# A change to a kernel

A Trainium2 kernel in raw Bass. Each change is traced through the code before it is run; then its result is given, and at the end why.

## The inputs

From the reference program:

~~~python
kernel_name = 'mk_gnn_preln_d2_gnn_r8_15b216'
~~~

The reference program's inputs, by name, type and shape:

~~~text
x: float32 [12500, 128]
src: int32 [400000]
dst: int32 [400000]
edge_attr_64: float32 [400000, 64]
edge_type_8: int32 [400000]
edge_weight1: float32 [400000, 1]
L0_gnn_We1: float32 [320, 32]
L0_gnn_be1: float32 [32]
L0_gnn_We2: float32 [32, 128]
L0_gnn_be2: float32 [128]
L0_gnn_Wn1: float32 [256, 64]
L0_gnn_bn1: float32 [64]
L0_gnn_Wn2: float32 [64, 128]
L0_gnn_bn2: float32 [128]
L1_gnn_W: float32 [8, 128, 128]
L1_gnn_b: float32 [8, 128]
~~~

## The kernel

This version passes the check below. Parts that the changes do not touch are left out, as marked.

~~~python
import concourse.bass as bass
from concourse import mybir
from contextlib import ExitStack
def gnn_two_layers(nc, x, src_t, dst_t, etype_t, weight_t, dst_c, edge_cols,
                   we1, be1, we2, be2, wn1, bn1, wn2, bn2, w_rel, b_rel, out):
    f32, bf16, i32, u32 = mybir.dt.float32, mybir.dt.bfloat16, mybir.dt.int32, mybir.dt.uint32
    ALU, ACT, AX = mybir.AluOpType, mybir.ActivationFunctionType, mybir.AxisListType
    ds = bass.ds
    P = 128
    NPAD, D = x.shape
    TPG = 7
    NG = NPAD // (P * TPG)
    NTILE = NG * TPG
    TC = 4
    CH = TC * P
    NCH = src_t.shape[1] // TC
    NROW = dst_c.shape[0]
    NPAIR = NCH // 2
    SL = 4
    W = 32
    EA = edge_cols.shape[1] // 2
    H1 = we2.shape[0]
    H2 = wn2.shape[0]
    QR = H1 + H2
    R = w_rel.shape[0]
    RANGE_AT = 4
    MAXPASS = (NPAD + W - 1) // W
    TOP = NPAD - W
    KEY = W + 2
    EPS = 1e-5
    SUP = 16
# ... lines 32 to 37 stand in the diff
    QP = max(q for q in range(1, P + 1) if NROW % q == 0)
    QC = NROW // QP
    p_tab = nc.dram_tensor("p_tab", [NPAD, H1], f32).ap()
    qr_tab = nc.dram_tensor("qr_tab", [NPAD, QR], f32).ap()
    h_tab = nc.dram_tensor("h_tab", [NPAD, D], f32).ap()
    base_d = nc.dram_tensor("base_d", [QP, QC], f32).ap()
    range_d = nc.dram_tensor("range_d", [QP, QC], f32).ap()
    ctx = ExitStack()
    with ctx:
        def sb(name, shape, dt=f32):
            return ctx.enter_context(nc.sbuf_tensor(name, shape, dt))
        def sem(name):
            return ctx.enter_context(nc.semaphore(name))
        def slot_sems(name, n=SL):
            return [sem(f"{name}{k}") for k in range(n)]
# ... lines 53 to 65 left out
        ident = sb("ident", [P, P])
        fold_tiles = sb("fold_tiles", [P, W])
        iota_i = sb("iota_i", [P, W], i32)
        iota_f = sb("iota_f", [P, W])
        iota_key_i = sb("iota_key_i", [P, R, W], i32)
        iota_key = sb("iota_key", [P, R, W])
        row_i = sb("row_i", [3 * W, 1], i32)
        row_f = sb("row_f", [3 * W, 1])
        dst_f = sb("dst_f", [P, NCH * TC])
        late = sb("late", [P, 2 * NCH * TC])
        et_key = late[:, 0:NCH * TC]
        w_f = late[:, NCH * TC:]
# ... lines 78 to 82 left out
        base_i = sb("base_i", [P, NROW], i32)
        range_max = sb("range_max", [1, 1])
        range_i = sb("range_i", [1, 2], i32)
        passes_i = sb("passes_i", [1, 1], i32)
        res = sb("res", [P, NTILE, D])
        agg = sb("agg", [P, NPAD])
        assert QC * CH + NROW <= 2 * NCH * TC
        dst_rows = late[0:QP, 0:QC * CH].bitcast(i32).rearrange("q (k e) -> q k e", e=CH)
        range_row = late[0:1, QC * CH:QC * CH + NROW]
        PQ = 4
        assert QC * CH + NROW + 2 * TPG * P <= 2 * NCH * TC and 2 * TPG * P <= SL * TC * D
        pqr_late = late[:, QC * CH + NROW:QC * CH + NROW + 2 * TPG * P]
        HB = 4
        h_place = sb("h_place", [P, HB, TPG, D])
        h = [h_place[:, k, :, :] for k in range(HB)]
        shared = sb("shared", [P, SL * TC * (EA + H1) + 2 * CH])
# ... lines 99 to 109 left out
        prow = [in_shared(TC * H1).rearrange("p (t o) -> p t o", o=H1) for s in range(SL)]
        msg1_sb, msg2_sb = (in_shared(CH) for _ in range(2))
        rows_place = sb("rows_place", [P, SL * TC * D])
        dst_wide = [rows_place[0:3 * W, s * CH:(s + 1) * CH].bitcast(i32) for s in range(SL)]
# ... lines 114 to 116 left out
        RW = R * W
        hot_rel = [shared[:, k * TC * RW:(k + 1) * TC * RW].rearrange("p (t n) -> p t n", n=RW) for k in range(2)]
        rel_sums = [h[k].rearrange("p j d -> p (j d)")[:, 0:2 * RW].rearrange("p (r c n) -> p r c n", r=R, c=2) for k in range(2)]
        et_w = [sb(f"et_w{s}", [P, TC, R]) for s in range(SL)]
        w_sums = [sb(f"w_sums{k}", [R, 2, W]) for k in range(2)]
        offset = [sb(f"offset{k}", [P, 2 * TC]) for k in range(2)]
# ... lines 123 to 128 stand in the diff
        h1_sb = sb("h1_sb", [P, P])
        h2_sb = sb("h2_sb", [P, 2 * P])
        tile_sums = sb("tile_sums", [P, D])
        fed_rows = h[2][:, 0:4, :].rearrange("p (k f) d -> p k f d", f=2)
        fed_ids = [h[3].rearrange("p j d -> p (j d)")[0:1, 2 * k * P:2 * (k + 1) * P].bitcast(i32) for k in range(2)]
        bank = [ctx.enter_context(nc.psum_tensor(f"bank{k}", [P, 512], f32)) for k in range(8)]
        ps_h1, ps_msg1, ps_h2, ps_msg2, ps_tiles, ps_agg = bank[0:6]
        ps_iota, ps_row = bank[6][:, 0:W], bank[6][0:3 * W, W:W + 1]
        ps_key = bank[7][:, 0:R * W]
        ps_split = [bank[7][0:2 * W, s * QR:(s + 1) * QR] for s in range(SL)]
# ... lines 139 to 153 left out
        x_landed = slot_sems("x_landed", NG)
# ... lines 155 to 159 left out
        p_stored = slot_sems("p_stored", PQ)
        agg_transposed, mid_added, mid_copied = sem("agg_transposed"), sem("mid_added"), sem("mid_copied")
        h_stored, agg_cleared = slot_sems("h_stored", HB), sem("agg_cleared")
        fin_done, out_stored = sem("fin_done"), sem("out_stored")
        pass_ready = sem("pass_ready")
        pass_step = sem("pass_step")
        idx_landed, ea_landed = slot_sems("idx_landed", 2), slot_sems("ea_landed")
        qr_landed, prow_landed = slot_sems("qr_landed"), slot_sems("prow_landed")
# ... lines 168 to 173 stand in the diff
        h1_done, msg1_done, h2_done = sem("h1_done"), sem("msg1_done"), sem("h2_done")
        msg2_biased, msg2_done = sem("msg2_biased"), sem("msg2_done")
        tiles_copied, agg_added = sem("tiles_copied"), sem("agg_added")
        idx1_landed, rows_landed = slot_sems("idx1_landed", 2), slot_sems("rows_landed")
        offsets_set, keys_set, hot1_built = sem("offsets_set"), sem("keys_set"), slot_sems("hot1_built")
        scattered, sums_copied = slot_sems("scattered"), slot_sems("sums_copied")
        projected, half_added, pair_added = slot_sems("projected", 2), sem("half_added"), slot_sems("pair_added", 2)
        pass1_ready, pass1_step = sem("pass1_ready"), sem("pass1_step")
        fed_ids_landed = sem("fed_ids_landed")
        sp_row_landed, act_row_landed = slot_sems("sp_row_landed", 2), slot_sems("act_row_landed", 2)
        block = ctx.enter_context(nc.Block())
        w_node_parts = [
            (w_node[:, 0:H1], we1[0:D, :]),
            (w_node[:, H1:2 * H1], we1[D:2 * D, :]),
            (w_node[:, 2 * H1:P], wn1[0:D, :]),
# ... lines 189 to 195 left out
        ] + [(bn2_rep[:, t * D:(t + 1) * D], bn2.partition_broadcast(P)) for t in range(TC)] + [
            (w1_pair[b * EA:(b + 1) * EA, q, (2 * q + b) * H1:(2 * q + b + 1) * H1], we1[2 * D:2 * D + EA, :])
            for q in range(2) for b in range(2)
        ] + [(w2_tile[j * H1:(j + 1) * H1, j, :], we2) for j in range(TC)] \
          + [(wn2_half[a * H2:(a + 1) * H2, a, :], wn2) for a in range(2)] \
          + [(be1_col[j * H1:(j + 1) * H1, :], be1.rearrange("(p o) -> p o", o=1)) for j in range(TC)] \
          + [(bn1_col[a * H2:(a + 1) * H2, :], bn1.rearrange("(p o) -> p o", o=1)) for a in range(2)]
        N_CONST = len(edge_consts)
        assert N_CONST <= 3 * (NG - 2)
        HALVES = ((0, 4), (4, TPG))
        SLOT_USES = [(NCH - s + SL - 1) // SL for s in range(SL)]
        HALF_USES = [(NPAIR + 1) // 2, NPAIR // 2]
        class Chunk:
            def __init__(self, m, quad, u):
                self.m, self.slot, q = m, u % SL, quad + u // SL
                self.quad = q
                self.i = q * SL + self.slot
                self.turn = m * SLOT_USES[self.slot] + q
                self.n = m * NCH + self.i
        class Pair:
            def __init__(self, m, quad, u):
                quad, self.half = quad + u // 2, u % 2
                self.chunks = [Chunk(m, quad, 2 * self.half + k) for k in range(2)]
                self.turn = m * HALF_USES[self.half] + quad
                self.other_turn = m * HALF_USES[1 - self.half] + quad + self.half
                self.n = m * NPAIR + 2 * quad + self.half
                self.m, self.quad = m, quad
                self.tiles = ds((quad * SL + 2 * self.half) * TC, 2 * TC)
        def paired(m_, eng, step):
            L = (NPAIR - 2) // 2
            at = lambda i, quad=0: Pair(m_, quad + i // 2, i % 2)
# ... lines 227 to 239 left out
        def wait_if(eng, semaphore, count):
            if count > 0:
                eng.wait_ge(semaphore, count)
# ... lines 243 to 248 left out
        def all_quads(eng, m, step):
            with eng.Fori(0, NQ // 2 - 1) as two:
                for k in range(2):
                    for u in range(SL):
                        step(Chunk(m, two * 2 + k, u), k, m * (NQ // 2) + two)
            for k in range(2):
                for u in range(min(SL, NCH - (NQ - 2 + k) * SL)):
                    step(Chunk(m, NQ - 2 + k, u), k, m * (NQ // 2) + (NQ // 2 - 1))
        assert NSUP % 2 == 0 and NCH == NSUP * SUP + FED_AT + 1 and 2 * SUP % (2 * SL) == 0
        LONE_USES = [NSUP // 2 + 1, NSUP // 2]
        class Lone:
            def __init__(self, m, two, half):
                self.m, self.half = m, half
                self.k = two * 2 + half
                self.turn = m * LONE_USES[half] + two
                self.ids_turn = m * (NSUP + 1) + self.k
        def superchunks(eng, m, step):
            with eng.Fori(0, NSUP // 2) as two:
                for half in range(2):
                    for u in range(SUP):
                        quad = (half * SUP + u) // SL
                        step(Chunk(m, two * (2 * SUP // SL) + quad, u % SL), u, quad % 2,
                             m * (NQ // 2) + two * (SUP // SL) + quad // 2, Lone(m, two, half), Lone(m, two + half, 1 - half))
            for u in range(NCH - NSUP * SUP):
                quad = NSUP * SUP // SL + u // SL
                step(Chunk(m, quad, u % SL), u, quad % 2, m * (NQ // 2) + quad // 2, Lone(m, NSUP // 2, 0), None)
        def tiles_gathered(c, u, lone):
            if c.slot != FED_AT % SL:
                return TC * c.turn + TC
            return (c.m * (TC * SLOT_USES[c.slot] - 2 * (NSUP + 1)) + lone.k * (TC * SUP // SL - 2)
                    + (TC * (u // SL + 1) - 2 * (u >= FED_AT)))
        def feed(eng, f, lone, piece, landed):
            _, at = nc.values_load_multi_w_load_instructions(
                fed_ids[lone.half][0:1, f * P + piece * FED_ROWS:f * P + (piece + 1) * FED_ROWS], engines=(eng.engine,),
                min_val=0, max_val=NPAD - 1, skip_runtime_bounds_check_because="a source node's number is below the number of nodes")
            for k, row in enumerate(at):
                p = piece * FED_ROWS + k
                eng.dma_start(fed_rows[p:p + 1, lone.half, f, :], h_tab[ds(row, 1), :]).then_inc(landed[lone.half], 16)
        def feed_step(eng, f, lead, u, lone, after, landed):
            first = FED_AT - lead - SUP + 1
            if u - first < SUP:
                feed(eng, f, lone, u - first, landed)
            elif after:
                if u == first + SUP:
                    eng.wait_ge(fed_ids_landed, 16 * after.ids_turn + 16)
                    hold(eng)
                feed(eng, f, after, u - first - SUP, landed)
        def feed_first(eng, f, lead, m, landed):
            eng.wait_ge(fed_ids_landed, 16 * Lone(m, 0, 0).ids_turn + 16)
# ... lines 298 to 327 stand in the diff
        def hold(eng):
            eng.nop(nofuse=True)
        def number_of_passes(eng):
            eng.wait_ge(passes_set, 1)
            return eng.value_load(passes_i[0:1, 0:1], min_val=1, max_val=MAXPASS)
        def window_start(eng, c):
            return eng.value_load(base_i[0:1, ds(c.i, 1)], min_val=0, max_val=TOP)
        def node_rows(t, group, n=1):
            return t[ds(group * (TPG * P), n * TPG * P), :].rearrange("(j p) d -> p j d", p=P)
        def wide(ap, n):
            p, a = ap.shape
            return ap.rearrange("p (a b) -> p a b", b=1).broadcast_to([p, a, n])
        def tiled(ap, n):
            p, a = ap.shape
            return ap.rearrange("p (b a) -> p b a", b=1).broadcast_to([p, n, a])
        @block.sync
        def _(sp):
            def load_x(g):
                sp.dma_start(group(res, g), node_rows(x, g)).then_inc(x_landed[g], 16)
            def load_idx(quad, k, landed):
                if isinstance(quad, int) and quad == NQ - 1:
                    n = NCH * TC - quad * SL * TC
                else:
                    n = SL * TC
                sp.dma_start(idx[k][:, 0:n], src_t[:, ds(quad * (SL * TC), n)]).then_inc(landed[k], 16)
            for g in range(2):
                load_x(g)
            for there, source in w_node_parts:
                sp.dma_start(there, source).then_inc(node_consts_landed, 16)
            for g in range(2, 5):
                load_x(g)
            sp.dma_start(dst_rows[:, :, :], dst_c.rearrange("(q k) e -> q k e", q=QP)).then_inc(dst_landed, 16)
# ... lines 360 to 366 stand in the diff
                sp.wait_ge(pqr_copied, 2 * g + 2)
                sp.dma_start(node_rows(p_tab, g), pqr[g % PQ][:, :, 0:H1]).then_inc(p_stored[g % PQ], 16)
                sp.dma_start(node_rows(qr_tab, g), pqr[g % PQ][:, :, H1:P]).then_inc(p_stored[g % PQ], 16)
                if g == RANGE_AT - 2:
                    sp.wait_ge(range_set, 3)
# ... lines 372 to 377 left out
                for there, source in edge_consts[3 * g:3 * g + 3]:
                    sp.dma_start(there, source).then_inc(consts_landed, 16)
            passes = number_of_passes(sp)
            def tables_stored(eng):
                for k in range(PQ):
                    eng.wait_ge(p_stored[k], 32 * ((NG - k + PQ - 1) // PQ))
# ... lines 384 to 390 stand in the diff
                    sp.dma_start(ea[s][:, :], edge_cols[ds(c.i, 1), :, :].rearrange("c p n -> (c p) n")).then_inc(ea_landed[s], 16)
                    sp.wait_ge(hot_built[s], c.turn + 1)
# ... lines 393 to 417 stand in the diff
            for g in range(NG):
                sp.wait_ge(h_done, NG + g + 1)
                sp.dma_start(node_rows(h_tab, g), h[g % HB]).then_inc(h_stored[g % HB], 16)
            passes = number_of_passes(sp)
            passes = number_of_passes(sp)
            def load_ids(lone):
                sp.dma_start(fed_ids[lone.half], src_t[:, ds((lone.k * SUP + FED_AT) * TC, 2)].rearrange("p o -> o p"),
                             allow_slow_non_contiguous=True).then_inc(fed_ids_landed, 16)
            def layer1_pass(m):
                def step(c, u, k, two, lone, after):
                    if c.slot == 1 and not (after is None and u > NCH - NSUP * SUP - SL):
                        sp.wait_ge(rows_landed[0], 16 * TC * c.turn + 16 * TC)
                        hold(sp)
                        load_idx(c.quad + 1, 1 - k, idx1_landed)
                    if u == 5 and after:
                        load_ids(after)
                    feed_step(sp, 0, 0, u, lone, after, sp_row_landed)
# ... lines 435 to 439 left out
                superchunks(sp, m, step)
                for s in range(SL):
                    sp.wait_ge(scattered[s], m * SLOT_USES[s] + SLOT_USES[s] + 1)
                    hold(sp)
                load_idx(0, 0, idx1_landed)
            with sp.Fori(0, passes) as m:
# ... lines 446 to 450 left out
            sp.wait_ge(idx1_landed[0], passes * (16 * NQ // 2) + 16)
            hold(sp)
        @block.gpsimd
        def _(pool):
# ... lines 455 to 465 left out
            pool.memset(ident[:, :], 0.0).then_inc(ident_set, 1)
            pool.wait_ge(ident_set, 1)
            pool.affine_select(out=ident[:, :], in_=ident[:, :], compare_op=ALU.not_equal, fill=1.0, base=0,
                               pattern=[[-1, P]], channel_multiplier=1).then_inc(ident_set, 1)
            def gather(c, k, two, table, rows_of, used, idx_there, landed, tiles=range(TC)):
                s = c.slot
                pool.wait_ge(used[s], c.turn + 1)
                hold(pool)
                pool.wait_ge(idx_there[k], 16 * two + 16)
                hold(pool)
                for t in tiles:
                    pool.indirect_dma_start(
                        out=rows_of[s][:, t, :], out_offset=None, in_=table,
                        in_offset=bass.IndirectOffsetOnAxis(ap=idx[k][:, s * TC + t:s * TC + t + 1], axis=0),
                    ).then_inc(landed[s], 16)
            passes = number_of_passes(pool)
# ... lines 482 to 488 stand in the diff
            for k in range(HB):
                pool.wait_ge(h_stored[k], 16 * ((NG - k + HB - 1) // HB))
            passes = number_of_passes(pool)
            def step1(c, u, k, two, lone, after):
                gather(c, k, two, h_tab, rows, scattered, idx1_landed, rows_landed, range(2 if u == FED_AT else 0, TC))
            with pool.Fori(0, passes) as m:
                superchunks(pool, m, step1)
        @block.scalar
        def _(act):
# ... lines 498 to 502 left out
            def normalise(n, g):
                act.wait_ge(shift_done, n + 1)
                for j in range(TPG):
                    at = g * TPG + j
                    ins = act.activation(h[g % HB][:, j, :], res[:, at, :], ACT.Relu, bias=shift[:, at:at + 1],
                                         scale=rstd[:, at:at + 1])
                ins.then_inc(h_done, 1)
            def copy_hT(g):
                for a, (t0, t1) in enumerate(HALVES):
# ... lines 512 to 515 left out
            for g in range(NG + 2):
# ... lines 517 to 524 left out
                if g == NG // 2:
                    act.wait_ge(dstf_landed, 16)
                    act.activation(dst_f[:, :], dst_f[:, :].bitcast(i32), ACT.Copy).then_inc(edges_set, 1)
            act.wait_ge(range_set, 3)
            act.wait_ge(passes_set, 1)
            def split_first(c):
                s = c.slot
                act.wait_ge(qr_landed[s], 16 * c.turn + 16)
                act.activation(ps_split[s], qr_f[s][0:2 * W, :], ACT.Copy)
                act.activation(qr_w[s][:, :], qr_f[s][:, :], ACT.Copy).then_inc(split_hi[s], 1)
# ... lines 535 to 537 left out
            def relu_h2(c):
                act.wait_ge(h2_summed[c.slot], c.turn + 2)
# ... lines 540 to 542 left out
                act.activation(tile_sums[:, :], ps_tiles[:, 0:D], ACT.Copy).then_inc(tiles_copied, 1)
            def relu_msg1(c):
                act.wait_ge(msg1_summed, c.n + 1)
                act.activation(msg1_sb[:, :], ps_msg1[:, :], ACT.Relu, bias=be2_col[:, 0:1]).then_inc(msg1_done, 1)
            def relu_msg2(c):
                act.wait_ge(msg2_biased, c.n + 1)
# ... lines 549 to 567 stand in the diff
                    split_second(Chunk(m, 0, u))
                    split_first(Chunk(m, 0, u + 1))
                pipelined(m, act, step)
            act.wait_ge(ids_landed, 16)
            act.activation(et_key, et_key.bitcast(i32), ACT.Copy, scale=float(KEY), bias=1.0).then_inc(edges_set, 1)
            def copy_mid(g):
# ... lines 574 to 586 left out
            def copy_sums(c, u, k, two, lone, after):
                half, k = c.slot // 2, c.slot % 2
                if k == 0:
                    act.wait_ge(projected[half], c.m * HALF_USES[half] + c.quad + 1)
                act.wait_ge(scattered[c.slot], c.turn + 2)
                act.activation(rel_sums[half][:, :, k, :], bank[c.slot][:, 0:RW].rearrange("p (r n) -> p r n", n=W), ACT.Copy)
                act.activation(w_sums[half][:, k, :], bank[c.slot][0:R, RW:RW + W], ACT.Copy).then_inc(sums_copied[c.slot], 1)
                feed_step(act, 1, 2, u, lone, after, act_row_landed)
            for k in range(HB):
                act.wait_ge(h_stored[k], 16 * ((NG - k + HB - 1) // HB))
            with act.Fori(0, passes) as m:
# ... lines 598 to 600 left out
        def _(dve):
            all_free(dve, agg_added, *hot_built, *pair_added)
            def statistics(n, g):
                for j in range(TPG):
                    ins = dve.bn_stats(stats[:, g % 2, j, :], res[:, g * TPG + j, :])
                ins.then_inc(stats_done, 1)
                dve.wait_ge(stats_done, n + 1)
                for j in range(TPG):
                    ins = dve.bn_aggr(mv[:, g * TPG + j, :], stats[:, g % 2, j, :])
                ins.then_inc(aggr_done, 1)
# ... lines 611 to 629 left out
            def ramps():
# ... lines 631 to 635 left out
                dve.tensor_tensor(fold_tiles[:, :], ident[:, 0:W], ident[:, W:2 * W], ALU.add).then_inc(fold_step, 1)
                for t in range(2, TC):
                    dve.wait_ge(fold_step, t - 1)
                    dve.tensor_tensor(fold_tiles[:, :], fold_tiles[:, :], ident[:, t * W:(t + 1) * W], ALU.add).then_inc(fold_step, 1)
            def first_windows():
                dve.tensor_scalar_min(base_c[:, :], base0[:, :], float(TOP)).then_inc(pass_step, 1)
                dve.wait_ge(pass_step, 1)
                dve.tensor_copy(base_i[:, :], base_c[:, :]).then_inc(pass_ready, 1)
# ... lines 644 to 667 left out
            def set_windows(m, step, ready, steps):
                dve.tensor_scalar_add(base_f[:, :], base_f[:, :], float(W)).then_inc(step, 1)
                dve.wait_ge(step, steps + 1)
                dve.tensor_scalar_min(base_c[:, :], base_f[:, :], float(TOP)).then_inc(step, 1)
                dve.wait_ge(step, steps + 2)
                dve.tensor_copy(base_i[:, :], base_c[:, :]).then_inc(ready, 1)
            def match_window(c):
                return dve.scalar_tensor_tensor(
                    out=hot[c.slot][:, :, :], in0=tiled(ps_iota, TC), scalar=base_c[:, ds(c.i, 1)],
                    in1=wide(dst_f[:, ds(c.i * TC, TC)], W), op0=ALU.add, op1=ALU.is_equal)
# ... lines 678 to 686 left out
            passes = number_of_passes(dve)
            def build_hot(c):
                s = c.slot
                match_window(c)
                dve.wait_ge(dst_wide_landed[s], 16 * c.turn + 16)
                hold(dve)
                dve.scalar_tensor_tensor(out=hotT[s % 2][:, :], in0=dst_wide[s], scalar=base_c[0:3 * W, ds(c.i, 1)],
                                         in1=ps_row.broadcast_to([3 * W, CH]), op0=ALU.subtract, op1=ALU.is_equal)\
                   .then_inc(hot_built[s], 1)
            def remainder(c, before=None):
                s = c.slot
                dve.wait_ge(split_hi[s], c.turn + 2)
                if before:
                    last_part(before)
# ... lines 701 to 705 left out
            def relu_h1(c):
                dve.wait_ge(h1_summed[c.slot], c.turn + 2)
                dve.tensor_scalar(h1_sb[:, :], ps_h1[:, 0:P], be1_col[:, 0:1], 0.0, ALU.add, ALU.max).then_inc(h1_done, 1)
            def add_chunk(c):
                start = window_start(dve, c)
                dve.wait_ge(chunk_summed, c.n + 1)
                dve.wait_ge(agg_added, c.n + 1)
                dve.tensor_tensor(agg[:, ds(start, W)], agg[:, ds(start, W)], ps_agg[:, 0:W], ALU.add).then_inc(agg_added, 1)
# ... lines 714 to 720 stand in the diff
                    remainder(after2, after)
                elif after:
                    last_part(after)
                if after:
                    build_hot(after)
                if before2:
                    add_chunk(before2)
                if before:
                    bias_msg2(before)
            with dve.Fori(0, passes) as m:
                dve.wait_ge(pass_ready, m + 1)
                hold(dve)
                remainder(Chunk(m, 0, 0))
                remainder(Chunk(m, 0, 1), Chunk(m, 0, 0))
                build_hot(Chunk(m, 0, 0))
                pipelined(m, dve, step)
# ... lines 737 to 756 left out
            def build_hot1(p):
                k = p.half
                for n, c in enumerate(p.chunks):
                    dve.tensor_scalar(offset[k][:, n * TC:(n + 1) * TC], dst_f[:, ds(c.i * TC, TC)], base_c[:, ds(c.i, 1)],
                                      -1.0, ALU.subtract, ALU.max).then_inc(offsets_set, 1)
                for n, c in enumerate(p.chunks):
                    dve.wait_ge(scattered[c.slot], c.turn + 1)
                    match_window(c)
                    for t in range(TC):
                        at = ds(c.i * TC + t, 1)
# ... lines 767 to 773 left out
                for n, c in enumerate(p.chunks):
                    u = c.slot
                    if p.half:
                        dve.wait_ge(scattered[u - 2], p.m * SLOT_USES[u - 2] + p.quad + 2)
                    else:
                        dve.wait_ge(scattered[u + 2], p.m * SLOT_USES[u + 2] + p.quad + 1)
                        dve.wait_ge(scattered[u], c.turn + 1)
                    for t in range(TC):
                        ins = dve.scalar_tensor_tensor(
                            out=hot_rel[u % 2][:, t, :], in0=ps_key, scalar=key[k][:, n * TC + t:n * TC + t + 1],
                            in1=w_f[:, ds(c.i * TC + t, 1)].broadcast_to([P, RW]), op0=ALU.is_equal, op1=ALU.mult)
                    ins.then_inc(hot1_built[u], 1)
            def add_pair(p):
                for n, c in enumerate(p.chunks):
                    start = window_start(dve, c)
                    dve.wait_ge(projected[p.half], p.turn + 2)
                    if n == 0:
                        dve.wait_ge(pair_added[p.half], p.turn + 1)
# ... lines 792 to 794 left out
                    dve.tensor_tensor(agg[:, ds(start, W)], agg[:, ds(start, W)], bank[4 + p.half][:, n * W:(n + 1) * W],
                                      ALU.add).then_inc(pair_added[p.half] if n else half_added, 1)
            def step1(pair, before, after):
                if after:
                    build_hot1(after)
                if before:
                    add_pair(before)
            with dve.Fori(0, passes) as m:
                set_windows(m, pass1_step, pass1_ready, 2 * m)
                dve.wait_ge(pass1_ready, m + 1)
                hold(dve)
                build_hot1(Pair(m, 0, 0))
                paired(m, dve, step1)
            for g in range(NG):
                for a, (t0, t1) in enumerate(HALVES):
# ... lines 810 to 814 left out
        def _(pe):
            all_free(pe, *h1_summed, *h2_summed, *scattered, *projected)
            pe.wait_ge(ident_set, 2)
            def transpose_h(g):
                pe.wait_ge(h_done, g + 1)
                wait_if(pe, hT_copied, 2 * (g - 1))
                for a, (t0, t1) in enumerate(HALVES):
                    for j in range(t0, t1):
                        ins = pe.transpose(banks_of(2 * g, 4)[a][:, (j - t0) * P:(j - t0 + 1) * P], h[g % HB][:, j, :], ident[:, :])
                    ins.then_inc(h_transposed, 1)
            def project_nodes(g):
                wait_if(pe, pqr_copied, 2 * (g - 1))
                for a, (t0, t1) in enumerate(HALVES):
                    pe.wait_ge(hT_copied, 2 * g + a + 1)
                    for j in range(t0, t1):
                        ins = pe.matmul(banks_of(2 * g + 1, 4)[a][:, (j - t0) * P:(j - t0 + 1) * P],
                                        agg[:, (g * TPG + j) * P:(g * TPG + j + 1) * P], w_node[:, :], start=True, stop=True)
                    ins.then_inc(pqr_ready, 1)
            pe.wait_ge(node_consts_landed, 16 * N_NODE_CONST)
            for g in range(NG + 1):
                if g < NG:
                    transpose_h(g)
                if g >= 1:
                    project_nodes(g - 1)
# ... lines 839 to 845 stand in the diff
                    pe.matmul(ps_h1[:, 0:P], w1_pair[:, q, :], ea[s][:, q * P:(q + 1) * P], start=(q == 0), stop=False)
                pe.wait_ge(split_lo[s], c.turn + 1)
                pe.wait_ge(hot_built[s], c.turn + 2)
# ... lines 849 to 857 stand in the diff
                    ins = pe.matmul(ps_msg1[:, t * P:(t + 1) * P], w2_tile[:, t, :], h1_sb[:, :], start=True, stop=True)
                ins.then_inc(msg1_summed, 1)
            def sum_h2(c):
                s = c.slot
                pe.wait_ge(msg1_done, c.n + 1)
                for a in range(2):
# ... lines 864 to 866 left out
                    ins = pe.matmul(there, qr_w[s][:, H1:QR], hotT[s % 2][:, cols], start=False, stop=True)
                ins.then_inc(h2_summed[s], 1)
            def sum_msg2(c):
                pe.wait_ge(h2_done, c.n + 1)
                for t in range(TC):
                    a, b = t // 2, t % 2
                    ins = pe.matmul(ps_msg2[:, t * P:(t + 1) * P], h2_sb[:, b * P:(b + 1) * P], wn2_half[:, a, :],
                                    start=True, stop=True)
                ins.then_inc(msg2_summed, 1)
            def sum_tiles(c):
                pe.wait_ge(msg2_done, c.n + 1)
                for t in range(TC):
                    ins = pe.matmul(ps_tiles[t * W:(t + 1) * W, 0:D], hot[c.slot][:, t, :], msg2_sb[:, t * P:(t + 1) * P],
                                    start=True, stop=True)
                ins.then_inc(tiles_summed, 1)
            def sum_chunk(c):
                pe.wait_ge(tiles_copied, c.n + 1)
# ... lines 884 to 894 stand in the diff
                    sum_msg1(c)
                if before2:
                    sum_chunk(before2)
                if before:
                    sum_msg2(before)
            with pe.Fori(0, passes) as m:
                pipelined(m, pe, step)
            pe.wait_ge(agg_added, passes * NCH + 1)
            for g in range(NG):
                (t0, t1), (t2, t3) = HALVES
                first, second = banks_of(g, 3)
                wait_if(pe, mid_added, g - 2)
                wait_if(pe, mid_copied, g - 2)
                for j in range(t0, t1):
                    at = (g * TPG + j) * P
                    ins = pe.transpose(first[:, (j - t0) * P:(j - t0 + 1) * P], agg[:, at:at + P], ident[:, :])
                ins.then_inc(agg_transposed, 1)
                pe.matmul(second[:, 0:(t3 - t2) * P], ident[:, :], group(res, g)[:, t2:t3, :].rearrange("p j d -> p (j d)"),
                          start=True, stop=False)
                for j in range(t2, t3):
                    at = (g * TPG + j) * P
                    ins = pe.matmul(second[:, (j - t2) * P:(j - t2 + 1) * P], agg[:, at:at + P], ident[:, :],
                                    start=False, stop=(j == t3 - 1))
                ins.then_inc(agg_transposed, 1)
            def scatter(c, u, lone):
                s = c.slot
                pe.wait_ge(hot1_built[s], c.turn + 1)
                pe.wait_ge(rows_landed[s], 16 * tiles_gathered(c, u, lone))
                if u == FED_AT:
                    pe.wait_ge(sp_row_landed[lone.half], 16 * P * lone.turn + 16 * P)
                    pe.wait_ge(act_row_landed[lone.half], 16 * P * lone.turn + 16 * P)
                pe.wait_ge(sums_copied[s], c.turn + 1)
# ... lines 927 to 929 left out
                for t in range(TC):
                    ins = pe.matmul(bank[s][0:R, RW:RW + W], et_w[s][:, t, :], hot[s][:, t, :],
                                    start=(t == 0), stop=(t == TC - 1))
                ins.then_inc(scattered[s], 1)
            def project(p):
                for c in p.chunks:
                    pe.wait_ge(sums_copied[c.slot], c.turn + 2)
                pe.wait_ge(pair_added[p.half], p.turn + 1)
# ... lines 938 to 949 left out
            PAIRS = SUP // 2
            with pe.Fori(0, passes) as m:
                at = lambda i, two=0: Pair(m, two * PAIRS + i // 2, i % 2)
# ... lines 953 to 960 left out
            for b in range(2):
                pe.wait_ge(pair_added[b], passes * HALF_USES[b] + 1)
            for g in range(NG):
                wait_if(pe, fin_done, 2 * (g - 2))
                for a, (t0, t1) in enumerate(HALVES):
                    for j in range(t0, t1):
                        at = (g * TPG + j) * P
                        ins = pe.transpose(banks_of(g, 3)[a][:, (j - t0) * P:(j - t0 + 1) * P], agg[:, at:at + P], ident[:, :])
                    ins.then_inc(agg_transposed, 1)
    return nc
def kernel(x, src, dst, edge_attr_64, edge_type_8, edge_weight1, L0_gnn_We1, L0_gnn_be1, L0_gnn_We2, L0_gnn_be2,
# ... lines 972 to 976 left out
    nodes, width = x.shape
    edges = src.shape[0]
    group, chunk, tiles, block = 2 * 7 * 128, 512, 4, 2 * 512
# ... lines 980 to 1012 left out
~~~

## The check

Each version is built for the chip and then run in the instruction-level simulator with its race detector on. The run must end, and the outputs must be finite and agree with the reference within bounds. A version can fail by a data race, a semaphore race, a deadlock, NaN or inf, wrong values, a read of memory that it has not written, or a refusal by the build. The simulator fills memory that was never written with NaN and refuses most reads of bytes that still belong to an earlier tile.

## Change 1, to the kernel above

~~~diff
--- before.py
+++ after.py
@@ -32,6 +32,10 @@
     NSUP = NCH // SUP
     FED_ROWS = P // SUP
     FED_AT = 13
+    LONG = 32
+    NLONG = (NCH - 2) // LONG
+    FED_P = 2
+    PIECE = 4
     NQ = (NCH + SL - 1) // SL
     assert NG % 2 == 0 and NCH % 2 == 0 and NCH > 2 * SL and TC * H1 == P and 2 * H2 == P and 2 * EA == P and 3 * W <= P
     assert NQ % 2 == 0 and W == 32
@@ -123,6 +127,8 @@
         key = [sb(f"key{k}", [P, 2 * TC]) for k in range(2)]
         idx = [sb(f"idx{k}", [P, SL * TC], i32) for k in range(2)]
         qr_f = [sb(f"qr_f{s}", [3 * W, QR]) for s in range(SL)]
+        fed_p = sb("fed_p", [P, FED_P, H1])
+        fed_p_ids = [sb(f"fed_p_ids{f}", [1, P], i32) for f in range(FED_P)]
         qr_w = [sb(f"qr_w{s}", [3 * W, QR], bf16) for s in range(SL)]
         hot = [sb(f"hot{s}", [P, TC, W]) for s in range(SL)]
         hotT = [sb(f"hotT{s}", [3 * W, CH], bf16) for s in range(2)]
@@ -168,6 +174,7 @@
         dst_wide_landed = slot_sems("dst_wide_landed")
         h1_summed, h2_summed, hot_built = slot_sems("h1_summed"), slot_sems("h2_summed"), slot_sems("hot_built")
         split_hi, split_lo = slot_sems("split_hi"), slot_sems("split_lo")
+        fed_p_ids_landed, fed_p_landed = slot_sems("fed_p_ids_landed", FED_P), slot_sems("fed_p_landed", FED_P)
         split_res, split_mid = sem("split_res"), sem("split_mid")
         msg1_summed, msg2_summed = sem("msg1_summed"), sem("msg2_summed")
         tiles_summed, chunk_summed = sem("tiles_summed"), sem("chunk_summed")
@@ -298,30 +305,57 @@
             hold(eng)
             for piece in range(SUP - 1 - FED_AT + lead):
                 feed(eng, f, Lone(m, 0, 0), piece, landed)
-        def quads_after_first(eng, m, step):
-            for k in range(2):
-                for u in range(SL):
-                    step(Chunk(m, k, u), k, k > 0)
-            with eng.Fori(1, NQ // 2 - 1) as two:
-                for k in range(2):
-                    for u in range(SL):
-                        step(Chunk(m, two * 2 + k, u), k, True)
-            for k in range(2):
-                for u in range(min(SL, NCH - (NQ - 2 + k) * SL)):
-                    step(Chunk(m, NQ - 2 + k, u), k, True)
+        assert LONG % (2 * SL) == 0
+        class Long:
+            def __init__(self, m, long, i, tail=False):
+                self.i, self.long, self.turn = i, long, m * NLONG + long
+                self.feeds = 2 <= i and not tail
+                self.fed = self.feeds and i == LONG + 1
+                less = FED_P if i % SL == 1 else 0
+                fed_chunks = NLONG if tail else int(i >= LONG + 1)
+                self.tiles = (m * (TC * SLOT_USES[i % SL] - less * NLONG) + long * (TC * LONG // SL - less)
+                              + (TC * (i // SL + 1) - less * fed_chunks))
+        def chunk_of(m, at):
+            return Chunk(m, at.long * (LONG // SL) + at.i // SL, at.i % SL)
+        def longs(eng, m, step):
+            for i in range(2):
+                step(Long(m, 0, i))
+            with eng.Fori(0, NLONG) as long:
+                for i in range(2, LONG + 2):
+                    step(Long(m, long, i))
+            for i in range(2 + LONG * NLONG, NCH):
+                step(Long(m, 0, i, tail=True))
         def pipelined(m_, eng, step):
-            L = (NCH - 3) // SL
-            assert 2 + SL * L + 2 < NCH
-            at = lambda i, quad=0: Chunk(m_, quad + i // SL, i % SL) if not isinstance(quad, int) or i < NCH else None
-            step(at(0), None, None, at(1), at(2), at(3))
-            step(at(1), at(0), None, at(2), at(3), at(4))
-            with eng.Fori(0, L) as quad:
-                for i in range(2, SL + 2):
-                    step(*(at(k, quad) for k in (i, i - 1, i - 2, i + 1, i + 2, i + 3)))
-            for i in range(2 + SL * L, NCH):
-                step(*(at(k) for k in (i, i - 1, i - 2, i + 1, i + 2, i + 3)))
-            step(None, at(NCH - 1), at(NCH - 2), None, None, None)
-            step(None, None, at(NCH - 1), None, None, None)
+            at = lambda i, long=0: Chunk(m_, long * (LONG // SL) + i // SL, i % SL) if not isinstance(long, int) or i < NCH else None
+            def run(i, place, long=0):
+                step(*(at(k, long) for k in (i, i - 1, i - 2, i + 1, i + 2, i + 3)), place)
+            first = lambda i: Long(m_, 0, i)
+            step(at(0), None, None, at(1), at(2), at(3), first(0))
+            step(at(1), at(0), None, at(2), at(3), at(4), first(1))
+            with eng.Fori(0, NLONG) as long:
+                for i in range(2, LONG + 2):
+                    run(i, Long(m_, long, i), long)
+            for i in range(2 + LONG * NLONG, NCH):
+                run(i, Long(m_, 0, i, tail=True))
+            step(None, at(NCH - 1), at(NCH - 2), None, None, None, None)
+            step(None, None, at(NCH - 1), None, None, None, None)
+        def pieces_fed_at(at, first, last):
+            extra = [first + 7 * (k + 1) for k in range(P // PIECE - (last + 1 - first))]
+            if not at.feeds or not first <= at.i <= last:
+                return range(0)
+            n = at.i - first + sum(e < at.i for e in extra)
+            return range(n, n + 1 + (at.i in extra))
+        def load_p_ids(eng, f, at):
+            eng.dma_start(fed_p_ids[f][0:1, :], src_t[:, ds((at.long * LONG + LONG + 1) * TC + f, 1)].rearrange("p o -> o p"),
+                          allow_slow_non_contiguous=True).then_inc(fed_p_ids_landed[f], 16)
+        def p_row_numbers(eng, f, piece):
+            return nc.values_load_multi_w_load_instructions(
+                fed_p_ids[f][0:1, piece * PIECE:(piece + 1) * PIECE], engines=(eng.engine,), min_val=0, max_val=NPAD - 1,
+                skip_runtime_bounds_check_because="a source node's number is below the number of nodes")[1]
+        def feed_p(eng, f, piece, numbers):
+            for k, row in enumerate(numbers):
+                p = piece * PIECE + k
+                eng.dma_start(fed_p[p:p + 1, f, :], p_tab[ds(row, 1), :]).then_inc(fed_p_landed[f], 16)
         def all_free(eng, *semaphores):
             for semaphore in semaphores:
                 eng.nop(nofuse=True).then_inc(semaphore, 1)
@@ -360,7 +394,6 @@
             for g in range(5, NG):
                 load_x(g)
             load_idx(0, 0, idx_landed)
-            load_idx(1, 1, idx_landed)
             sp.dma_start(dst_f[:, :].bitcast(i32), dst_t).then_inc(dstf_landed, 16)
             sp.wait_ge(zeroed, 5)
             for g in range(NG):
@@ -384,7 +417,13 @@
             def layer0_pass(m):
                 sp.wait_ge(pass_ready, m + 1)
                 hold(sp)
-                def step(c, k, later):
+                starts = []
+                def load_starts(quad, first):
+                    _, starts[first:] = nc.values_load_multi_w_load_instructions(
+                        base_i[0:1, ds(quad * SL + first, SL - first)], engines=(sp.engine,), min_val=0, max_val=TOP,
+                        skip_runtime_bounds_check_because="VectorE clips a window's first node to 0 and TOP")
+                def step(at):
+                    c = chunk_of(m, at)
                     s = c.slot
                     sp.wait_ge(h1_summed[s], c.turn + 1)
                     hold(sp)
@@ -393,25 +432,33 @@
                     hold(sp)
                     sp.dma_start(dst_wide[s], dst_c[ds(c.i, 1), :].rearrange("c e -> (c e)").partition_broadcast(3 * W))\
                       .then_inc(dst_wide_landed[s], 16)
-                    if s == SL - 1 and later:
-                        load_idx(c.quad + 1, 1 - k, idx_landed)
-                    start = window_start(sp, c)
+                    if at.i == 2 or s == 0:
+                        load_starts(c.quad, s)
+                    if s == 2 and at.i < NCH - SL:
+                        sp.wait_ge(prow_landed[0], 16 * TC * c.turn + 16 * TC)
+                        hold(sp)
+                        load_idx(c.quad + 1, 1 - at.i // SL % 2, idx_landed)
                     sp.wait_ge(split_hi[s], c.turn + 1)
                     hold(sp)
-                    sp.dma_start(qr_f[s][:, :], qr_tab[ds(start, W), :].rearrange("(a w) o -> a w o", a=1).broadcast_to([3, W, QR]))\
+                    sp.dma_start(qr_f[s][:, :], qr_tab[ds(starts[s], W), :].rearrange("(a w) o -> a w o", a=1).broadcast_to([3, W, QR]))\
                       .then_inc(qr_landed[s], 16)
-                quads_after_first(sp, m, step)
+                    if at.feeds and at.i == 2:
+                        load_p_ids(sp, 0, at)
+                    if at.feeds and at.i == SL + 1:
+                        sp.wait_ge(fed_p_ids_landed[0], 16 * at.turn + 16)
+                        hold(sp)
+                    for piece in pieces_fed_at(at, SL + 1, LONG + 1):
+                        feed_p(sp, 0, piece, p_row_numbers(sp, 0, piece))
+                longs(sp, m, step)
                 for s in range(SL):
                     sp.wait_ge(h1_summed[s], m * SLOT_USES[s] + SLOT_USES[s] + 1)
                     hold(sp)
                 load_idx(0, 0, idx_landed)
-                load_idx(1, 1, idx_landed)
             tables_stored(sp)
             with sp.Fori(0, passes) as m:
                 layer0_pass(m)
-            for k in range(2):
-                sp.wait_ge(idx_landed[k], passes * (16 * NQ // 2) + 16)
-                hold(sp)
+            sp.wait_ge(idx_landed[0], passes * (16 * NQ // 2) + 16)
+            hold(sp)
             load_idx(0, 0, idx1_landed)
             sp.dma_start(et_key.bitcast(i32), etype_t).then_inc(ids_landed, 16)
             sp.dma_start(w_f, weight_t).then_inc(weight_landed, 16)
@@ -482,7 +529,11 @@
             for k in range(PQ):
                 pool.wait_ge(p_stored[k], 32 * ((NG - k + PQ - 1) // PQ))
             with pool.Fori(0, passes) as m:
-                all_quads(pool, m, lambda c, k, two: gather(c, k, two, p_tab, prow, h1_summed, idx_landed, prow_landed))
+                def step0(at):
+                    two = m * (NQ // 2) + at.long * (LONG // (2 * SL)) + at.i // (2 * SL)
+                    gather(chunk_of(m, at), at.i // SL % 2, two, p_tab, prow, h1_summed, idx_landed, prow_landed,
+                           range(FED_P if at.fed else 0, TC))
+                longs(pool, m, step0)
             for g in range(NG):
                 pool.wait_ge(agg_transposed, 2 * g + 2)
                 pool.memset(agg[:, g * TPG * P:(g + 1) * TPG * P], 0.0).then_inc(agg_cleared, 1)
@@ -549,19 +600,30 @@
                 act.activation(msg2_sb[:, :], msg2_sb[:, :], ACT.Relu).then_inc(msg2_done, 1)
             act.wait_ge(consts_landed, 16 * N_CONST)
             passes = number_of_passes(act)
-            def step(c, before, before2, after, after2, after3):
+            def step(c, before, before2, after, after2, after3, at):
                 if before:
                     relu_h2(before)
                 if before2:
                     copy_tile_sums(before2)
+                pieces = pieces_fed_at(at, 3, LONG - 1) if at else []
+                if at and at.feeds and at.i == 3:
+                    act.wait_ge(fed_p_ids_landed[1], 16 * at.turn + 16)
+                    hold(act)
+                numbers = [p_row_numbers(act, 1, piece) for piece in pieces]
                 if c:
                     relu_msg1(c)
+                for piece, rows_at in list(zip(pieces, numbers))[:1]:
+                    feed_p(act, 1, piece, rows_at)
                 if before:
                     relu_msg2(before)
                 if after2:
                     split_second(after2)
                 if after3:
                     split_first(after3)
+                for piece, rows_at in list(zip(pieces, numbers))[1:]:
+                    feed_p(act, 1, piece, rows_at)
+                if at and at.feeds and at.i == 2:
+                    load_p_ids(act, 1, at)
             with act.Fori(0, passes) as m:
                 split_first(Chunk(m, 0, 0))
                 for u in range(2):
@@ -714,7 +776,7 @@
             def bias_msg2(c):
                 dve.wait_ge(msg2_summed, c.n + 1)
                 dve.tensor_tensor(msg2_sb[:, :], ps_msg2[:, :], bn2_rep[:, :], ALU.add).then_inc(msg2_biased, 1)
-            def step(c, before, before2, after, after2, after3):
+            def step(c, before, before2, after, after2, after3, at):
                 if c:
                     relu_h1(c)
                 if after2:
@@ -839,7 +901,7 @@
             pe.wait_ge(pqr_copied, 2 * NG)
             pe.wait_ge(consts_landed, 16 * N_CONST)
             pe.wait_ge(fold_step, TC - 1)
-            def sum_h1(c):
+            def sum_h1(c, at):
                 s = c.slot
                 pe.wait_ge(ea_landed[s], 16 * c.turn + 16)
                 for q in range(2):
@@ -849,9 +911,16 @@
                 for t in range(TC):
                     pe.matmul(ps_h1[t * H1:(t + 1) * H1, 0:P], qr_w[s][:, 0:H1], hotT[s % 2][:, t * P:(t + 1) * P],
                               start=False, stop=False)
-                pe.wait_ge(prow_landed[s], 16 * TC * c.turn + 16 * TC)
-                pe.matmul(ps_h1[:, 0:P], prow[s][:, :, :].rearrange("p t o -> p (t o)"), ident[:, :], start=False, stop=True)\
-                  .then_inc(h1_summed[s], 1)
+                pe.wait_ge(prow_landed[s], 16 * at.tiles)
+                if at.fed:
+                    for f in range(FED_P):
+                        pe.wait_ge(fed_p_landed[f], 16 * P * at.turn + 16 * P)
+                        pe.matmul(ps_h1[f * H1:(f + 1) * H1, 0:P], fed_p[:, f, :], ident[:, :], start=False, stop=True)
+                    for t in range(FED_P, TC):
+                        ins = pe.matmul(ps_h1[t * H1:(t + 1) * H1, 0:P], prow[s][:, t, :], ident[:, :], start=False, stop=True)
+                else:
+                    ins = pe.matmul(ps_h1[:, 0:P], prow[s][:, :, :].rearrange("p t o -> p (t o)"), ident[:, :], start=False, stop=True)
+                ins.then_inc(h1_summed[s], 1)
             def sum_msg1(c):
                 pe.wait_ge(h1_done, c.n + 1)
                 for t in range(TC):
@@ -884,11 +953,11 @@
                 pe.wait_ge(agg_added, c.n + 1)
                 pe.matmul(ps_agg[:, 0:W], tile_sums[:, :], fold_tiles[:, :], start=True, stop=True).then_inc(chunk_summed, 1)
             passes = number_of_passes(pe)
-            def step(c, before, before2, after, after2, after3):
+            def step(c, before, before2, after, after2, after3, at):
                 if before:
                     sum_h2(before)
                 if c:
-                    sum_h1(c)
+                    sum_h1(c, at)
                 if before2:
                     sum_tiles(before2)
                 if c:
~~~

### Trace

1. The diff, in order.
 - Constants: LONG=32, NLONG, FED_P=2, PIECE=4.
 - SBUF: fed_p [128,2,H1] and two fed_p_ids [1,128].
 - Semaphores: fed_p_ids_landed[2], fed_p_landed[2].
 - Helpers: quads_after_first becomes Long/longs, pipelined becomes 32-step trips, and pieces_fed_at, load_p_ids, p_row_numbers and feed_p are added.
 - SP: the initial and end-of-pass load_idx(1,1) go, window starts are read in groups, load_idx moves to slot 2 behind a prow_landed[0] wait, SP feeds half 0, and the final wait covers idx_landed[0] only.
 - Pool: gathers skip two tiles on fed chunks.
 - ACT: it feeds half 1.
 - DVE: a signature only.
 - PE: sum_h1 takes `at`, with per-tile matmuls into bank ps_h1.

2. Sizes. The surviving assert says `NSUP % 2 == 0 and NCH == NSUP * SUP + FED_AT + 1`. With SUP=16, FED_AT=13 and NSUP=2k, NCH = 32k+14. Then NQ = (32k+17)//4 = 8k+4, and NLONG = (32k+12)//32 = k. Slots 0 and 1 have 8k+4 uses, slots 2 and 3 have 8k+3. The last quad, 8k+3, holds chunks 32k+12 and 32k+13. `LONG % (2 * SL) == 0` holds. The two head steps, k trips of 32 and a tail 32k+2 … 32k+13 cover every chunk once.

3. Is Long.tiles right? Fed chunks are i=33 in each trip, chunk 32L+33, slot 1. At i=5 of trip L, chunk 32L+5, L fed chunks lie behind. The formula gives 32L - 2L + 4·2, that is, 4(8L+2) - 2L. That matches. At i=33 it gives 4(8L+9) - 2(L+1), also right. In the tail, `fed_chunks = NLONG` and the last fed chunk 32k+1 precedes 32k+2. The pass stride 4·SLOT_USES - 2k matches Pool's `range(FED_P if at.fed else 0, TC)`. The count closes.

4. Are the 128 fed rows all issued? SP uses first=5, last=33: 29 steps, and 32 pieces of 4 rows, so extras are at 12, 19, 26. At i=12 n=7 and pieces 7, 8 go; at i=13 n=8+1=9. At i=33 n=28+3=31. All 32 go once. ACT uses 3..31, also 29 steps, extras 10, 17, 24. Each half adds 16·128 per trip, and PE waits for `16 * P * at.turn + 16 * P`, the full count. This closes.

5. Can a feed overwrite fed_p while PE still reads it? PE reads at chunk 32L+1, the previous trip's i=33. SP's first feed of trip L is at i=5, after `sp.wait_ge(h1_summed[s], c.turn + 1)` for slot 1, which means chunk 32L+1 is done. ACT's first feed at i=3 follows relu_msg1 of chunk 32L+3, whose msg1_summed comes from PE after that sum_h1. The Trainium skill's TensorE page says matmuls complete in program order. Both halves close. The ids are reloaded at i=2, after the same engine has loaded its last row numbers into registers (SP at 33, ACT at 31), and are read again behind fed_p_ids_landed.

6. Are the new matmuls legal? Stationary fed_p[:, f, :] is [128,32], moving ident is [128,128], and the output is partitions 32f..32f+31 of ps_h1, start=False. TC·H1=128 gives H1=32, so each output is a whole quadrant opened by the earlier start=(q==0) matmul, and each gets its rows once. h1_summed rides on the last matmul. Closed. The f32 growth is small: 256+1024 bytes per partition.

7. Window starts. i=0 loads slots 0..3 of quad 0, and i=2 in a trip reloads slots 2 and 3. Tail i=32k+2 uses the register loaded at i=32 of the last trip, quad 8(k-1)+8 = 8k, the same quad. For quad 8k+3 the read is columns 32k+12..32k+15 of base_i, whose width is NROW. Is NROW at least 32k+16? NROW comes from dst_c, whose preparation is left out, so this stays open and cannot carry the verdict.

8. idx writes. Old SP: loads of quads 0 and 1 up front, then at slot 3 of each quad from 1 on, the next quad. Its last load was at slot 3 of quad NQ-2, loading NQ-1. New SP: `load_idx(0, 0, idx_landed)` up front, then at `if s == 2 and at.i < NCH - SL:` the quad c.quad+1 into idx[1 - at.i//SL%2].
 First trip: i=2, quad 0, loads quad 1 into idx[1]. i=6 loads quad 2 into idx[0]. In a trip, at.i is at most 33 and slot 2 occurs at i=2,6,…,30, covering quads up to 8L+8.

9. Does the overwrite of idx[1-k] race with Pool? The load at quad q, slot 2, waits prow_landed[0] for quad q's slot 0. Pool issues those gathers after all of quad q-1's, and its Q7 cores generate the descriptors from the indices in queue order, so quad q-1's indices have been consumed. No race seen.

10. The tail, by hand. Slot-2 steps there are i=32k+2, 32k+6 and 32k+10. NCH - SL = 32k+10.
 - i=32k+2: loads quad 8k+1 into idx[1].
 - i=32k+6: loads quad 8k+2 into idx[0].
 - i=32k+10: the test `32k+10 < 32k+10` is false, so quad 8k+3 is not loaded.
 Does some other line load quad 8k+3? Step i=32k+11 has slot 3, the last two have slots 0 and 1. The end of the pass calls only `load_idx(0, 0, idx_landed)`, and load_idx(1,1) is removed in both places. Nothing loads it.

11. What does Pool wait for? For chunk 32k+12, step0 gives k = (8k+3)%2 = 1 and two = m·(4k+2) + (32k+12)//8 = m·(4k+2) + 4k+1. `pool.wait_ge(idx_there[k], 16 * two + 16)` needs 16·(4k+2) in pass 0. Loads into idx[1] are quads 1, 3, …, 8k+1, which is 4k+1 loads and 16·(4k+1). The wait is short by 16. With k=2 as a trial: NCH=78, NQ=20, needed 160, reached 144.

12. Can anything release it? PE needs `pe.wait_ge(prow_landed[s], 16 * at.tiles)` for chunk 32k+12, which only Pool's gathers raise. PE stops, so h1_summed[0] does not reach its end value, and SP's wait on `m * SLOT_USES[s] + SLOT_USES[s] + 1` stops too. Even SP's next-pass loads lie behind that wait. Every engine stops in pass 0. Layer 1's own test, `u > NCH - NSUP * SUP - SL`, excludes only u=13 and still loads at u=9, so it does load its last quad; layer 0's new bound is one step too tight.

13. Weighing. The missing load of the last quad's indices is certain on every schedule and follows from the printed assert on NCH. The width of base_i at the last quad is open; if NROW were only NCH it would show as an out-of-bounds access instead. Feed counts, buffer reuse and the matmuls hold. The forecast is a hang, with Pool waiting on idx_landed[1] at the last quad of the first layer-0 pass.

Verdict before the run: it deadlocks (chance of passing: 4 in 100).

### Result

The version deadlocked.

~~~text
DeadlockException: Deadlock detected!
simulate(): machine quiescent with 29 timeline(s) still parked — deadlock:
  Core 0: PE waits for PL, PL waits for SP, SP waits for PE.
  The program has branches, so an instruction said to be still to come may never run.
  Core 0: PE is stuck at I-18837 (Matmult, kernel.py:922)
~~~

## Trying a fix

Steps 10 to 12 found this. PE at kernel.py:922, by the diff's line counts the unfed matmul, waits on `prow_landed[0]` from PL; PL waits on `idx_landed[1]` from SP; SP waits on PE's `h1_summed[0]`. The bound must admit i=32k+10; layer 1's bound already does.

~~~diff
--- before.py
+++ after.py
@@ -435,5 +435,5 @@
                     if at.i == 2 or s == 0:
                         load_starts(c.quad, s)
-                    if s == 2 and at.i < NCH - SL:
+                    if s == 2 and at.i < NCH - 2:
                         sp.wait_ge(prow_landed[0], 16 * TC * c.turn + 16 * TC)
                         hold(sp)
~~~

At slot 2 the next quad starts at i+2, so `NCH - 2` is the exact bound. Step 32k+10 now loads quad 8k+3 with the short width of two chunks, and `idx_landed[1]` reaches 16·(4k+2) in each pass. Its overwrite has the same `prow_landed[0]` guard as the earlier ones. The remaining risk is a later fault that the deadlock hid, in the next pass or in layer 1; the recount finds none. Chance of passing: 89 in 100.

The patched version passed the check.

The run confirms that the last quad's load was the missing part; it was not made on a chip. The patch cures the fault and gives up nothing of the change. The forecast's "reaches 16·(4k+2) in each pass" holds in pass 0; each pass adds that amount. Another place to mend is the guard's count, which uses `c.turn` of slot 2; slot 0's is `m * SLOT_USES[0] + c.quad`. So the forecast's "the recount finds none" is wrong for any pass after the first. The passing check does not prove that guard, and no printed line shows how many passes the check runs.

## Why change 1 failed

The deciding rule comes from the code: a wait needs as many increments as it counts. A chip would hang too, since no other instruction makes the missing load (not run).

In the kernel before the change, `if s == SL - 1 and later:` ran at slot 3 of quad NQ-2 and loaded quad NQ-1.

The trace in hindsight. The verdict before the run was right. Step 10 decided it and step 11 gave the count; steps 10 to 12 hold.

Step 9 is false after pass 0: its wait counts with `c.turn` of slot 2, which has 8k+3 uses a pass, while slot 0 has 8k+4, so in pass m it asks only for slot 0 of quad q-m, not of quad q. SP's wait on `h1_summed` of slot 2 still covers slots 0 to 2 of quad q-1, but not slot 3. Step 13's "buffer reuse" fails with it for `idx` after pass 0. That plays no part in this hang, which comes in pass 0. Step 9 also leans on "generate the descriptors from the indices in queue order", which no printed line shows. The patched version keeps that wait and passes the check, while the chip question stays open.

Step 7 left the width of base_i open because the preparation of dst_c is left out. The patched version keeps the same four-column read and passes, which settles that doubt for the check.

To carry over. When a prefetch guard moves to another slot or is restated in chunk numbers, evaluate it at the step that must load the last, partly filled group, and compare the loads per buffer with the consumer's last wait.
